# A change to a kernel

A Trainium2 kernel in raw Bass for eight cores. Each change is traced through the code before it is run; then its result is given, and at the end why.

## The inputs

The reference program's inputs, by name, type and shape, before any split over the cores:

~~~text
L0_attn_x: float32 [4, 4096, 1024]
L0_attn_w_down_q: float32 [512, 1024]
L0_attn_w_down_kv: float32 [512, 1024]
L0_attn_w_up_q: float32 [1024, 512]
L0_attn_w_up_k: float32 [1024, 512]
L0_attn_w_up_v: float32 [1024, 512]
L0_attn_w_out: float32 [1024, 1024]
L0_attn_ln_scale: float32 [1024]
L0_attn_ln_bias: float32 [1024]
L0_ffn_attention_mask: float32 [4, 1, 4096, 4096]
L0_ffn_position_ids: int32 [4, 4096]
L0_ffn_router_w: float32 [1024, 1]
L0_ffn_router_b: float32 [1]
L0_ffn_wq: float32 [1024, 1024]
L0_ffn_wk: float32 [1024, 1024]
L0_ffn_wv: float32 [1024, 1024]
L0_ffn_wo: float32 [1024, 1024]
L0_ffn_w1: float32 [1024, 4096]
L0_ffn_w2: float32 [4096, 1024]
L0_ffn_ln1: float32 [1024]
L0_ffn_ln2: float32 [1024]
~~~

## The kernel

This version passes the check below. Parts that the changes do not touch are left out, as marked.

~~~python
import numpy as np
import ml_dtypes
import concourse.bass as bass
import concourse.mybir as mybir
from concourse.bass_core_rust import IndirectOffsetOnAxis
F32 = mybir.dt.float32
BF16 = mybir.dt.bfloat16
I32 = mybir.dt.int32
AF = mybir.ActivationFunctionType
ALU = mybir.AluOpType
AXX = mybir.AxisListType.X
C0G = 0.7978845608028654
# ... lines 13 to 15 left out
S, SQ, D, C, F = 4096, 2048, 1024, 512, 4096
NP = 8
NT = S // 128
NQT = SQ // 128
NBLK = S // 512
NQB = SQ // 512
DC, CC = D // 128, C // 128
KSEL, KC = 512, 511
NKC = S // 128
NU = NP * NQB
NS = NU * NKC
# ... lines 27 to 32 stand in the diff
    t = np.arange(S, dtype=np.float64)[perm]
# ... lines 34 to 60 left out
CONST_SPECS = [
# ... lines 62 to 70 left out
        self.last = None
    def up(self, sem):
        self.n[sem.name] = self.n.get(sem.name, 0) + 1
        self.k += 1
        self.last = (sem, self.n[sem.name])
        return sem, 1
class Side:
    def __init__(self, head, ffn, proj, outp):
        self.head = head
        self.ffn, self.proj, self.outp = ffn, proj, outp
        self.pair, self.due, self.done = 0, [], -1
# ... lines 82 to 96 stand in the diff
                if end:
# ... lines 98 to 104 left out
    def units(self):
        while self.due:
# ... lines 107 to 112 stand in the diff
                yield from self.outp(u - (NU - NQB))
            self.done = u
    def run(self):
        for _ in self.head:
            yield
        while True:
            yield from self.units()
            ran = False
            for end in self.ffn:
                ran = True
                if end is None:
                    yield from self.fill()
                    continue
                yield
# ... lines 127 to 137 stand in the diff
                        if end:
                            break
                    else:
                        self.open.discard(p)
            if not ran:
                yield
    def step(self, i):
        self.now = i
        u, kc = divmod(i, NKC)
        if kc == 12 and u > 0:
            self.due.append(u - 1)
        next(self.steps)
        if i % (NQB * NKC) == NQB * NKC - 1:
# ... lines 151 to 169 stand in the diff
    "a_bh a_bt a_c a_ex a_fex a_fl a_h a_ht a_own a_r a_r1 a_rm a_sin a_th a_un a_zt dA0 dA1 dA2 dA3 dBS dBX "
# ... lines 171 to 177 stand in the diff
    def ein(name, shape, dt=F32):
# ... lines 179 to 184 left out
    wdq_t = ein("wdq_t", [D, C]); wdkv_t = ein("wdkv_t", [D, C])
    wuq_t = ein("wuq_t", [C, D]); wuk_t = ein("wuk_t", [C, D]); wuv_t = ein("wuv_t", [C, D])
    wo_t = ein("wo_t", [D, D])
    g2_in = ein("g2", [128, DC]); b2_in = ein("b2", [128, DC])
    rw_in = ein("rw", [D]); rb_in = ein("rb", [1])
# ... lines 190 to 192 left out
    cst = {nm: ein(nm, sh, dt) for nm, sh, dt in CONST_SPECS}
# ... lines 194 to 204 left out
    ckv = sb("ckv", [128, CC, S], BF16)
    cq = sb("cq", [128, CC, SQ], BF16)
# ... lines 207 to 212 left out
    r_q = sb("r_q", [128, 512], BF16)
    r_s = sb("r_s", [128, 512], BF16)
# ... lines 215 to 221 left out
    rln, r12, nmr, w_pm = (den[:, NT * k:NT * k + NT] for k in range(4))
# ... lines 223 to 229 left out
    idbf = sb("idbf", [128, 128], BF16)
# ... lines 231 to 233 left out
    before = sb("before", [32, 32], BF16)
    small = sb("small", [128, 7], F32)
    g2c = sb("g2c", [128, DC], F32)
    b2c = sb("b2c", [128, DC], F32)
    b2bf = sb("b2bf", [128, DC], BF16)
    vb = sb("vb", [128, 2 * CC], F32)
    rbc = sb("rbc", [128, 1], F32)
    mv = sb("mv", [128, NT, 2], F32)
# ... lines 242 to 252 left out
    stc = sb("stc", [128, 4, 8], F32)
    rm = sb("rm", [128, 4, 3], F32)
    FKB = 66
    FA = sb("FA", [128, FKB * 512], BF16)
    def fb(kb, n):
        return FA[:, int(kb * 512):int(kb * 512) + n]
    def ff(kb, n):
        return FA[:, int(kb * 512):int(kb * 512) + 2 * n].bitcast(F32)
    def fi(kb, n):
        return FA[:, int(kb * 512):int(kb * 512) + 2 * n].bitcast(I32)
    xb = [ff(kb, D) for kb in (0, 4, 8, 12, 56, 60)]
    hb_ = [fb(16 + 2 * j, D) for j in range(2)]
    ht = [fb(20 + 8 * j, DC * 512).rearrange("p (c t) -> p c t", c=DC) for j in range(2)]
    wdkv = fb(36, DC * C).rearrange("p (c o) -> p c o", c=DC)
    wdq = fb(44, DC * C).rearrange("p (c o) -> p c o", c=DC)
    rwb = ff(52, D)
    skv = pt.rearrange("p r q -> p (r q)").bitcast(F32).rearrange("p (c o) -> p c o", c=DC)
    sq = kt.rearrange("p a t -> p (a t)").bitcast(F32).rearrange("p (c o) -> p c o", c=DC)
    ukv, uq = (cq[:, 2 * k:2 * k + 2, :].rearrange("p a t -> p (a t)").rearrange("p (c o) -> p c o", c=DC) for k in range(2))
# ... lines 272 to 287 left out
    fcos, fsin = ff(24, 512), ff(26, 512)
# ... lines 289 to 293 left out
    hn = fb(60, D)
    th, tw, tz = ff(62, 512), ff(64, 512), fi(60, 512)
    tzf = ff(60, 512)
    fq = [fb(36 + 2 * j, 512) for j in range(2)]
    fk = [fb(37 + 2 * j, 512) for j in range(2)]
# ... lines 299 to 304 stand in the diff
    x1t = fb(28, DC * 512).rearrange("p (c t) -> p c t", c=DC)
    h1g = fb(36, 8 * 512).rearrange("p (c t) -> p c t", c=8)
    w1s = [fb(44 + 2 * j, DC * 128).rearrange("p (c f) -> p c f", c=DC) for j in range(4)]
# ... lines 308 to 317 left out
    e10, e5, e11 = small[:, 3:4], small[:, 4:5], small[:, 5:6]
    pcol1, invb, sgnb = small[:, 0:1], small[:, 1:2], small[:, 2:3]
    PS = nc.alloc_psum_tensor("PS", [128, 2048], F32).ap()
    PA = nc.alloc_psum_tensor("PA", [128, 512], F32).ap()
    PB = nc.alloc_psum_tensor("PB", [128, 512], F32).ap()
    PG = nc.alloc_psum_tensor("PG", [128, 1024], F32).ap()
    gb = [PG[:, 0:512], PG[:, 512:1024]]
    tpb = [PS[:, 0:512].bitcast(BF16), PS[:, 512:1024].bitcast(BF16)]
    cb = [PS[:, 1024:1536], PS[:, 1536:2048], PA, PB]
# ... lines 327 to 330 left out
    def unit(u):
        return u // NQB, u % NQB
    sem = {n: nc.alloc_semaphore(n) for n in SEMS}
# ... lines 334 to 339 stand in the diff
        def bank(key=None):
            k = t.k
            if k >= 2:
                e.wait_ge(sem["v_turn"], k - 1)
# ... lines 344 to 380 left out
                e.wait_ge(sem["dUB"], 48)
# ... lines 382 to 389 left out
        def outp(qb):
            e.wait_ge(sem["dWO"], 16)
            e.wait_ge(sem[f"dOT{qb % 2}"], 16 * (qb // 2 + 1))
            e.wait_ge(sem["v_ot"], NU - NQB + qb + 1)
            for c in range(4):
                for hb in range(2):
                    b = bank(("op", qb, c, hb))
                    for pr in range(NP):
                        src = ot[qb % 2][:, pr, c * 128:(c + 1) * 128] if pr < NP - 1 else o_buf(NU - NQB + qb)[:, c * 128:(c + 1) * 128]
# ... lines 399 to 403 left out
        def ffn():
# ... lines 405 to 447 left out
                e.wait_ge(sem["v_oh"], it + 1)
# ... lines 449 to 458 left out
            e.wait_ge(sem["v_dig"], 1)
# ... lines 460 to 470 left out
                e.wait_ge(sem["v_hn"], c + 1)
# ... lines 472 to 484 left out
                    e.wait_ge(sem["v_turn"], TURN[("hn", c)])
# ... lines 486 to 508 left out
            for fp in range(NP):
                for kc in range(4):
# ... lines 511 to 517 stand in the diff
                        yield True
                    yield None
                if fp + 1 < NP:
# ... lines 521 to 535 left out
                for kc in range(4):
# ... lines 537 to 539 left out
                    if kc == 1:
# ... lines 541 to 547 stand in the diff
                    b = bank(("fo", qn, c))
                    if c == 0:
                        e.wait_ge(sem[f"dWS{qn % 2}"], 160 + 16 * (qn // 2 + 1))
                        e.wait_ge(sem["v_fo"], NP)
                    for pr in range(NP):
                        m = e.matmul(b[:, 0:256], fo[:, pr, c * 128:(c + 1) * 128], wsl[qn % 2].rearrange("p (c o) -> p c o", c=DC)[:, pr, :],
                                     start=(pr == 0), stop=(pr == NP - 1))
                        if pr == 3:
# ... lines 556 to 562 stand in the diff
                    yield None
                b = bank(("x1t", c))
                e.wait_ge(sem["v_hn"], 4 + c + 1)
# ... lines 566 to 578 left out
                        e.wait_ge(sem["v_turn"], TURN[("x1t", 3)])
# ... lines 580 to 594 left out
                                e.wait_ge(sem["v_g"], 8 * g + (7 if f == 0 else 8))
# ... lines 596 to 600 left out
            for _ in range(FINAL_STEPS):
                yield None
        def head():
# ... lines 604 to 651 stand in the diff
                elif j == 1 and b2 < NQB:
                    for _ in q_turn(0, b2):
# ... lines 654 to 658 left out
        e.wait_ge(sem["a_ht"], NT)
        e.wait_ge(sem["a_c"], c_turns(NBLK - 1))
# ... lines 661 to 684 left out
        u, kc = divmod(i, NKC)
# ... lines 686 to 697 left out
    def tensor_av(e, q, cross):
        u, kc = divmod(4 * q, NKC)
# ... lines 700 to 709 left out
                e.wait_ge(sem["v_turn"], TURN[("v", p, kc // 4)])
        for k in range(kc, kc + 4):
            for low in range(2):
                h = low ^ cross
                r = slice(64 * low, 64 * low + 64)
                m = e.matmul(PB if h else PA, vt[r, p % 2, k, 64 * h:64 * h + 128], pt[r, k % RING, h * 512:(h + 1) * 512],
                             start=(k + cross == 0), stop=(k == NKC - 1 and cross == 1), skip_group_check=True)
        m.then_inc(sem["p_av" if cross else "p_al"], 1)
    def vector_prog(e):
# ... lines 719 to 725 stand in the diff
            return gb[t.k % 2]
        def own():
            e.wait_ge(*c.last)
        def rope(cos, sin, dst):
            b = turn()
            if not ropes[0]:
# ... lines 732 to 739 stand in the diff
            e.tensor_tensor(dst, r_q, cos, ALU.mult).then_inc(*c.up(sem["v_own"]))
            own()
            e.tensor_tensor(r_s, r_s, sin, ALU.mult).then_inc(*c.up(sem["v_own"]))
            own()
            e.tensor_tensor(dst, dst, r_s, ALU.add).then_inc(sem["v_rope"], 1)
            ropes[0] += 1
# ... lines 746 to 764 stand in the diff
            yield True
        def q_turn(p, tb):
# ... lines 767 to 775 left out
            e.tensor_copy(to[:, :, 0:3:2, :], b).then_inc(*t.up(sem["v_turn"]))
# ... lines 777 to 784 left out
        def head():
            for b2 in range(HEAD, NBLK):
                yield from k_turn(0, b2)
                yield from v_turn(0, b2)
        def quotient(u, k):
            if k == 0:
# ... lines 791 to 807 stand in the diff
                    e.wait_ge(sem["dBS"], 32 * BASES)
                if u >= NU - NQB + 2:
# ... lines 810 to 815 stand in the diff
                e.wait_ge(sem["a_bh"], j + 1)
                e.wait_ge(sem["a_bt"], j + 1)
                e.scalar_tensor_tensor(bs, bs, 1.0, den, ALU.add, ALU.mult).then_inc(sem["v_bs"], 1)
            elif k == 1:
                e.wait_ge(sem["v_bs"], 2 * j + 1)
                e.tensor_tensor(den, den, bs, ALU.mult).then_inc(sem["v_bs"], 1)
            elif k == 2:
                e.wait_ge(sem["v_bs"], 2 * j + 2)
                e.scalar_tensor_tensor(bx, den, 2.0, bx, ALU.mult, ALU.add).then_inc(sem["v_b"], 1)
# ... lines 825 to 836 left out
                    e.tensor_tensor(sg[:, h], b, sg[:, h], ALU.mult).then_inc(*t.up(sem["v_turn"]))
                    e.wait_ge(sem["v_turn"], t.k)
                    e.tensor_tensor(a[:, h], sg[:, h], a[:, h], ALU.add).then_inc(sem["v_y"], 1)
                    yield
        def ffn():
            lo, hi, st, thr, cnt, tmp, pas, nd = (tk[:, k:k + 1] for k in range(8))
            e.wait_ge(sem["v_wa"], 1)
            e.wait_ge(sem["p_c"], c_turns(NBLK - 1))
            e.wait_ge(sem["dCL"], 16 * NLATE)
            e.tensor_copy(tokf, tok).then_inc(*c.up(sem["v_own"]))
            e.tensor_reduce(tmp, w_all, AXX, ALU.max, apply_absolute_value=True).then_inc(*c.up(sem["v_own"]))
# ... lines 848 to 851 left out
            e.tensor_reduce(tmp, b[:, 0:128], AXX, ALU.max).then_inc(*t.up(sem["v_turn"]))
            e.wait_ge(sem["v_turn"], t.k)
            e.tensor_scalar(hi, tmp, 1.01, 1e-30, ALU.mult, ALU.add).then_inc(*c.up(sem["v_own"]))
            own()
            e.tensor_scalar(lo, hi, -1.0, None, ALU.mult).then_inc(*c.up(sem["v_own"]))
            yield True
            for r in range(ROUNDS):
                own()
                e.tensor_tensor(st, hi, lo, ALU.subtract).then_inc(*c.up(sem["v_own"]))
                own()
                e.tensor_scalar(st, st, 1.0 / (THR + 1), None, ALU.mult).then_inc(*c.up(sem["v_own"]))
                own()
                e.tensor_scalar(thrs, iota[:, 1:THR + 1], st, lo, ALU.mult, ALU.add).then_inc(*c.up(sem["v_own"]))
                own()
# ... lines 866 to 876 stand in the diff
                e.wait_ge(sem["v_turn"], t.k)
                e.tensor_scalar(tmp, pas, 1.0, None, ALU.add).then_inc(*c.up(sem["v_own"]))
                e.tensor_scalar(thr, pas, THR - 0.5, 1.0e30, ALU.is_ge, ALU.mult).then_inc(*c.up(sem["v_own"]))
                own()
                e.tensor_scalar(tmp, tmp, st, lo, ALU.mult, ALU.add).then_inc(*c.up(sem["v_own"]))
                own()
                e.tensor_tensor(tmp, tmp, thr, ALU.max).then_inc(*c.up(sem["v_own"]))
                own()
                e.tensor_tensor(hi, hi, tmp, ALU.min).then_inc(*c.up(sem["v_own"]))
                e.tensor_scalar(lo, pas, st, lo, ALU.mult, ALU.add).then_inc(*c.up(sem["v_own"]))
                yield True
            own()
            e.tensor_scalar(mhi, w_all, hi, None, ALU.is_ge).then_inc(*c.up(sem["v_own"]))
            e.tensor_scalar(mtmp, w_all, lo, None, ALU.is_ge).then_inc(*c.up(sem["v_own"]))
# ... lines 891 to 895 left out
            e.tensor_copy(crep, b[0:32, 0:128]).then_inc(*c.up(sem["v_own"]))
            e.tensor_reduce(tmp, b[:, 256:288], AXX, ALU.add).then_inc(*t.up(sem["v_turn"]))
            e.wait_ge(sem["v_turn"], t.k)
# ... lines 899 to 905 left out
            e.tensor_scalar(mtmp, b[:, 0:32], nd, None, ALU.is_le).then_inc(*t.up(sem["v_turn"]))
            e.wait_ge(sem["v_turn"], t.k)
            e.tensor_tensor(mtmp, mtmp, mtie, ALU.mult).then_inc(*c.up(sem["v_own"]))
# ... lines 909 to 916 left out
            e.tensor_copy(crep, b[0:32, 0:128]).then_inc(*t.up(sem["v_turn"]))
            e.wait_ge(sem["v_turn"], t.k)
# ... lines 919 to 923 left out
            e.scalar_tensor_tensor(rank, b[:, 0:32], 1.0 + KSEL, tokf, ALU.subtract, ALU.subtract).then_inc(*t.up(sem["v_turn"]))
            e.wait_ge(sem["v_turn"], t.k)
            e.tensor_tensor(rank, rank, msel, ALU.mult).then_inc(*c.up(sem["v_own"]))
            own()
            e.scalar_tensor_tensor(ridx, rank, float(KSEL), tokf, ALU.add, ALU.add).then_inc(*c.up(sem["v_own"]))
# ... lines 929 to 933 left out
                e.tensor_scalar(oh[it % 4], iota, ridx[:, it:it + 1], None, ALU.is_equal).then_inc(sem["v_oh"], 1)
# ... lines 935 to 945 left out
                              b[0:2, :].rearrange("d (g k i) -> d g k i", g=4, k=4)[:, :, k, :]).then_inc(*c.up(sem["v_own"]))
            own()
            e.tensor_copy(digits[0:2, :], b[0:2, :]).then_inc(*t.up(sem["v_turn"]))
            e.wait_ge(sem["v_turn"], t.k)
            e.tensor_scalar(padc, kpad[:, 0:1], -2.0 * S, 2.0 * S, ALU.mult, ALU.add).then_inc(sem["v_dig"], 1)
# ... lines 951 to 954 left out
            e.tensor_copy(self_, b[:, 0:8]).then_inc(*t.up(sem["v_turn"]))
            e.wait_ge(sem["v_turn"], t.k)
            e.wait_ge(sem["v_dig"], 1)
            e.tensor_scalar(self_[:, 3:8:4], self_[:, 3:8:4], padc, None, ALU.add).then_inc(*c.up(sem["v_own"]))
            own()
            e.tensor_copy(selc, self_).then_inc(sem["v_idx"], 1)
# ... lines 961 to 970 left out
                e.scalar_tensor_tensor(x, x, stc[:, k, 1:2], ln1b, ALU.subtract, ALU.mult).then_inc(*c.up(sem["v_own"]))
# ... lines 972 to 974 left out
                e.tensor_scalar(hn, x, stc[:, k, 3:4], None, ALU.mult).then_inc(sem["v_hn"], 1)
# ... lines 976 to 979 left out
                e.tensor_copy(hnt[:, :, k * 128:(k + 1) * 128], b.bitcast(BF16).rearrange("p (c t) -> p c t", c=DC)).then_inc(*t.up(sem["v_turn"]))
# ... lines 981 to 985 left out
            e.tensor_scalar(th, th, invb, None, ALU.mult).then_inc(*c.up(sem["v_own"]))
# ... lines 987 to 990 left out
                e.tensor_scalar(tw, th, 1.0 / TWO_PI, 0.5 + shift / TWO_PI, ALU.mult, ALU.add).then_inc(*c.up(sem["v_own"]))
                own()
                e.tensor_copy(tz, tw).then_inc(*c.up(sem["v_own"]))
                own()
                e.tensor_copy(tw, tz).then_inc(*c.up(sem["v_own"]))
                own()
                e.scalar_tensor_tensor(tw, tw, -TWO_PI, th, ALU.mult, ALU.add).then_inc(*c.up(sem["v_own"]))
                own()
                e.tensor_scalar(tw, tw, shift, None, ALU.add).then_inc(*c.up(sem["v_own"]))
# ... lines 1000 to 1040 left out
            for fp in range(NP):
# ... lines 1042 to 1059 left out
                yield False
# ... lines 1061 to 1067 stand in the diff
                b = turn()
                e.wait_ge(sem["a_fex"], 4 * fp + 4)
                e.reciprocal(ms[1][:, 0:512], b).then_inc(*t.up(sem["v_turn"]))
# ... lines 1071 to 1087 stand in the diff
            e.wait_ge(sem["v_turn"], t.k)
            for k in range(4):
# ... lines 1090 to 1098 stand in the diff
                    e.wait_ge(sem["a_rm"], 1)
                    e.wait_ge(sem["dL2"], 16)
                if k:
                    e.wait_ge(sem["p_turn"], TURN[("x1t", k - 1)])
                e.scalar_tensor_tensor(hn, x1[:, k, :], rm[:, k, 2:3], ln2b, ALU.mult, ALU.mult).then_inc(sem["v_hn"], 1)
# ... lines 1104 to 1113 left out
            for g in range(4):
# ... lines 1115 to 1135 left out
                for hb in range(2):
                    for k in range(4):
# ... lines 1138 to 1145 left out
                        o = x1[:, k, hb * 512:(hb + 1) * 512]
# ... lines 1147 to 1155 stand in the diff
                if k:
# ... lines 1157 to 1162 stand in the diff
            e.wait_ge(sem["v_pr"], 4)
            for _ in range(3):
                yield None
            for k in range(4):
                e.wait_ge(sem["a_zt"], k + 1)
# ... lines 1168 to 1176 stand in the diff
                    e.wait_ge(sem["v_z"], k + 1)
                yield None
        def mask_rows():
# ... lines 1180 to 1189 left out
            e.transpose(m2[part % 3][:, :, k, :], m1[n2 % 2][:, 512 * bh:512 * bh + 512].rearrange("p (b i) -> p b i", b=16)).then_inc(sem["v_mt"], 1)
# ... lines 1191 to 1208 stand in the diff
                if it >= 2:
# ... lines 1210 to 1213 left out
                e.bn_aggr(mv[:, it, :], bn[:, it % 2, :]).then_inc(sem["v_mv"], 1)
# ... lines 1215 to 1220 left out
            if it == NT:
# ... lines 1222 to 1230 left out
                e.wait_ge(sem["a_h"], NT)
# ... lines 1232 to 1234 left out
                e.tensor_copy(statt[:, :, 0], w_all).then_inc(*c.up(sem["v_own"]))
# ... lines 1236 to 1242 stand in the diff
                        pass
                elif j == 1 and b2 < NQB:
                    for _ in q_turn(0, b2):
                        pass
                elif j == 2:
                    for _ in v_turn(0, b2):
                        pass
# ... lines 1250 to 1262 stand in the diff
        c = Count()
# ... lines 1264 to 1284 left out
        def ffn():
# ... lines 1286 to 1315 left out
            for fp in range(NP):
# ... lines 1317 to 1328 left out
                else:
                    for _ in range(6):
# ... lines 1331 to 1342 stand in the diff
                    e.activation(rm[:, :, 2], rm[:, :, 2], AF.Exp, scale=-0.5).then_inc(sem["a_rm"], 1)
# ... lines 1344 to 1360 left out
                    yield from rest(3)
# ... lines 1362 to 1413 stand in the diff
                e.activation(rln, mv[:, :, 1], AF.Ln, bias=e5).then_inc(*c.up(sem["a_own"]))
                e.wait_ge(*c.last)
                e.activation(r1, rln, AF.Exp, scale=-0.5).then_inc(sem["a_r1"], 1)
                e.wait_ge(sem["a_r1"], 1)
                e.activation(rln, mv[:, :, 1], AF.Ln, bias=e11, scale=1.0 + 1e-6).then_inc(*c.up(sem["a_own"]))
# ... lines 1419 to 1458 left out
    def sync_prog(e):
        for it in range(NT):
            if it >= 6:
# ... lines 1462 to 1470 stand in the diff
                    e.dma_start(out=dst, in_=src).then_inc(sem["dCL"], 16)
        sync_base_in(e, 0)
        e.wait_ge(sem["p_c"], c_turns(NBLK - 1))
# ... lines 1474 to 1480 stand in the diff
                        e.wait_ge(sem["dBS"], 32 * (j + 1))
# ... lines 1482 to 1485 left out
            for part in range(8):
                if i == AT[("mt", part)]:
                    e.wait_ge(sem["v_mt"], 2 * (4 * (part // 2) + 3) + part % 2 + 1)
                    for g in range(4):
                        e.dma_start(out=mt_scr[part * 512:(part + 1) * 512, 128 * g:128 * g + 128].rearrange("(b i) q -> i b q", i=32),
                                    in_=m2[part % 3][32 * g:32 * g + 32].rearrange("i b k j -> i b (k j)")).then_inc(sem[f"dMT{part % 3}"], 16)
# ... lines 1492 to 1497 stand in the diff
            if i == AT["f"]:
                e.wait_ge(sem["v_turn"], TURN[("f", NP - 1)])
                e.dma_start(out=ln2b, in_=ln2_in.partition_broadcast(128)).then_inc(sem["dL2"], 16)
        e.wait_ge(sem["dZS"], 16 * 8)
        e.wait_ge(sem["dO0"], 16 * (NU - NQB) // 2)
        e.wait_ge(sem["dO1"], 16 * (NU - NQB) // 2)
# ... lines 1504 to 1533 left out
    def gpsimd_prog(e):
        c = Count()
        def own():
            e.wait_ge(*c.last)
        def gather(out, src, k, done, top=S):
            e.indirect_dma_start(out, None, src, IndirectOffsetOnAxis(selc[:, k:k + 1], 0), bounds_check=top - 1, oob_is_err=False).then_inc(sem[done], 16)
        e.memset(vt[:, :, :, 64:128], 1.0).then_inc(sem["g_vt"], 1)
# ... lines 1541 to 1551 stand in the diff
        for dst, src in ((wuk_b, wuk_t), (wuq_b, wuq_t), (wuv_b, wuv_t)):
            e.dma_start(out=dst, in_=src).then_inc(sem["dPC"], 16)
        e.wait_ge(sem["v_idx"], 1)
        e.memset(stc[:, 3, :], 0.0).then_inc(*c.up(sem["g_own"]))
# ... lines 1556 to 1698 left out
~~~

## The check

Each version is built for the chip and then run in the instruction-level simulator with its race detector on. The run must end, and the outputs must be finite and agree with the reference within bounds. A version can fail by a data race, a semaphore race, a deadlock, NaN or inf, wrong values, a read of memory that it has not written, or a refusal by the build. The simulator fills memory that was never written with NaN and refuses most reads of bytes that still belong to an earlier tile. The race detector takes semaphore waits and drains, with what follows from them, as order. Queue order serves between TensorE's matmuls and transposes, except in the row-tile case below; on another engine it does not order a compute instruction's write after an earlier compute instruction's read, whatever the distance. It also counts as data races, when nothing orders them, two engines on one PSUM bank and 32-partition quadrant, reads included; two matmuls from different row tiles of one tiling mode into one bank and quadrant; and two Pool instructions in which different Q7 cores both read or both write the same 16 partitions, the cores being counted from each operand's start partition. A wait on an engine's compute instruction covers its earlier compute instructions. Most reads of SBUF or PSUM bytes last written under another tensor's name are refused, padding included.

## Change 1, to the kernel above

~~~diff
--- before.py
+++ after.py
@@ -27,6 +27,7 @@
 HEAD = NBLK - 2
 RING = 8
 QUADS = NKC // 4
+PROJ_PACE = 5
 BIG = float(2 * S)
 SHUF = [i ^ 1 for i in range(32)]
 def host_constants(perm):
@@ -82,15 +83,18 @@
         self.left = {p: proj(p) for p in range(1, NP)}
         self.open = set(range(1, NP))
         self.ffn_open, self.spare = True, 0
-        self.now = 0
+        self.now, self.turns = 0, 0
         self.steps = self.run()
+    def may(self):
+        return self.turns * PROJ_PACE <= self.now % (NQB * NKC)
     def fill(self):
         if self.spare:
             self.spare -= 1
             return
         yield from self.units()
         p, n = self.pair + 1, 0
-        if p in self.open:
+        if p in self.open and self.may():
+            self.turns += 1
             for end in self.left[p]:
                 n += 1
                 yield
@@ -107,6 +111,7 @@
             u = self.due.pop(0)
             if u == NU - NQB:
                 for _ in self.ffn:
+                    print('flush',self.now)
                     yield
                 self.ffn_open = False
             if u >= NU - NQB:
@@ -127,11 +132,14 @@
                 if end:
                     break
             else:
+                self.ffn_open or print('x',end='')
+                if self.ffn_open: print('ffn end',self.now)
                 self.ffn_open = False
             for _ in range(1):
                 yield from self.units()
                 p = self.pair + 1
-                if p in self.open:
+                if p in self.open and self.may():
+                    self.turns += 1
                     for end in self.left[p]:
                         ran = True
                         yield
@@ -151,19 +159,24 @@
             while self.pair + 1 in self.open:
                 next(self.steps)
             self.pair += 1
+            self.turns = 0
     def finish(self):
         self.due.append(NU - 1)
         while self.done < NU - 1:
             next(self.steps)
-GATHER_STEPS = 12
+GATHER_STEPS = 16
 MASK_STEPS = 24
 POS_STEPS = 4
-FINAL_STEPS = 17
-BASE_AT = (12, 24)
+FINAL_STEPS = 29
+BASE_AT = (15, 26)
+BASE_OUT = (22, 31)
+QUOT_AT = (5, 6, 8, 9, 11, 12)
+X1_STEPS = 14
+RMS_STEPS = 12
 BASES = 2 * NQT
 THR = 32
 ROUNDS = 7
-ROUND_STEPS = 5
+ROUND_STEPS = 8
 NCONST = 4
 NLATE = 8
 SEMS = (
@@ -171,7 +184,7 @@
     "dC dL1 dL2 dMA0 dMA1 dMK dMT0 dMT1 dMT2 dO0 dO1 dOT0 dOT1 dPB dPC dPS dPW dRB dRW dSG0 dSG1 dST dSTW dTB dUA "
     "dUB dUK0 dUK1 dW10 dW11 dW12 dW13 dW20 dW21 dWD dWQ dCL dWO dWS0 dWS1 dX0 dX1 dX2 dX3 dX4 "
     "dX5 dXB dXS0 dXS1 dY0 dY1 dY2 dY3 dZS dZX0 dZX1 dZX2 dZX3 g_nb g_own g_vt p_al p_av p_c p_oh p_sc p_tp p_turn "
-    "p_vb v_b v_b2 v_bs v_dig v_fo v_g v_gw v_hn v_idx v_mt v_mv v_nh v_oh v_ot v_own v_pr "
+    "p_vb v_b v_b2 v_bs v_dig v_fo v_fr v_g v_gw v_hn v_idx v_mt v_mv v_nh v_oh v_ot v_own v_pr "
     "v_rm v_rope v_sc v_st v_tab v_tk v_turn v_u v_vb v_w v_wa v_y v_z ").split()
 def build_program():
     nc = bass.Bass("TRN2", target_bir_lowering=False, dynamic_dma_scratch_size=8192)
@@ -299,6 +312,7 @@
     fp_ = fb(40, 4 * 1024).rearrange("p (k q) -> p k q", k=4)
     ms = [ff(48, 1024), ff(60, 1024)]
     fot = ff(64, 512)
+    rtmp = ff(58, 512)
     fo = fb(52, NP * 512).rearrange("p (c t) -> p c t", c=NP)
     x1 = ff(0, 4 * D).rearrange("p (k o) -> p k o", k=4)
     ln2b = ff(24, D)
@@ -334,6 +348,10 @@
     TURN, ROPE, AT = {}, {}, {}
     def c_turns(b):
         return 0 if b < 0 else 4 * (b + 1) + 4 * min(b + 1, NQB)
+    def downs(b, j):
+        if b == 0:
+            return ([(0, 0), (0, 1), (0, 2), (0, 3)], [], [(1, 0), (1, 1)], [(1, 2), (1, 3)])[j]
+        return [(0, j), (1, j)] if b < NQB else [(0, j)]
     def tensor_prog(e):
         t = Count()
         ropes = [0]
@@ -511,7 +529,7 @@
                     for h in range(2):
                         b = bank()
                         if kc + h == 0:
-                            e.wait_ge(sem["v_turn"], TURN[("f", fp)])
+                            e.wait_ge(sem["v_fr"], 2 * fp + 2)
                         e.matmul(b, fk[fp % 2][64 * h:64 * h + 64, kc * 128:(kc + 1) * 128], fq[fp % 2][64 * h:64 * h + 64, :],
                                  start=True, stop=True).then_inc(*t.up(sem["p_turn"]))
                         TURN[("sc", fp, kc)] = t.k
@@ -541,7 +559,7 @@
                         yield False
                 m.then_inc(*t.up(sem["p_turn"]))
                 yield True
-            for _ in range(6):
+            for _ in range(X1_STEPS):
                 yield None
             for qn in range(4):
                 for c in range(4):
@@ -556,7 +574,7 @@
                             yield False
                     m.then_inc(*t.up(sem["p_turn"]))
                     yield True
-            for _ in range(8):
+            for _ in range(RMS_STEPS):
                 yield None
             for c in range(4):
                 for _ in range(2):
@@ -604,48 +622,52 @@
             for b2 in range(HEAD, NBLK):
                 yield from k_turn(0, b2)
                 yield from v_turn(0, b2)
+        def transposes(it):
+            e.wait_ge(sem["a_h"], it + 1)
+            if it >= 2:
+                e.wait_ge(sem["a_ht"], it - 1)
+            if it == 0:
+                e.wait_ge(sem["dC"], 16 * NCONST)
+            for dc in range(DC):
+                m = e.transpose(tpb[it % 2][:, dc * 128:(dc + 1) * 128], hb_[it % 2][:, dc * 128:(dc + 1) * 128], idbf)
+            m.then_inc(sem["p_tp"], 1)
+        def bias_products(row):
+            e.wait_ge(sem["a_un"], row + 1)
+            e.wait_ge(sem["v_b2"], 1)
+            for cs in range(CC):
+                for dc in range(DC):
+                    m = e.matmul(gb[1][:, 4 * row + cs:4 * row + cs + 1], (ukv, uq)[row][:, dc, cs * 128:(cs + 1) * 128], b2bf[:, dc:dc + 1],
+                                 start=(dc == 0), stop=(dc == DC - 1))
+            m.then_inc(sem["p_vb"], 1)
         nc_ = 0
         for it in range(NT + 4):
             tb, j = divmod(it, 4)
-            if it < NT:
-                e.wait_ge(sem["a_h"], it + 1)
-                if it >= 2:
-                    e.wait_ge(sem["a_ht"], it - 1)
-                if it == 0:
-                    e.wait_ge(sem["dC"], 16 * NCONST)
-                for dc in range(DC):
-                    m = e.transpose(tpb[it % 2][:, dc * 128:(dc + 1) * 128], hb_[it % 2][:, dc * 128:(dc + 1) * 128], idbf)
-                m.then_inc(sem["p_tp"], 1)
-            if it == 3:
-                e.wait_ge(sem["a_un"], 2)
-                e.wait_ge(sem["v_b2"], 1)
-                for row, w in ((0, ukv), (1, uq)):
-                    for cs in range(CC):
-                        for dc in range(DC):
-                            m = e.matmul(cb[3][:, 4 * row + cs:4 * row + cs + 1], w[:, dc, cs * 128:(cs + 1) * 128], b2bf[:, dc:dc + 1],
-                                         start=(dc == 0), stop=(dc == DC - 1))
-                m.then_inc(sem["p_vb"], 1)
+            if it == 8:
+                bias_products(1)
+            if it < NT and tb != 1:
+                transposes(it)
             b1 = tb - 1
             if 0 <= b1 < NBLK:
                 e.wait_ge(sem["a_ht"], 4 * (b1 + 1))
-                for w, on in ((wdkv, True), (wdq, b1 < NQB)):
-                    if not on:
-                        continue
-                    if nc_ < 2:
-                        e.wait_ge(sem["v_gw"], nc_ + 1)
-                    if nc_ == 3:
-                        e.wait_ge(sem["v_vb"], 1)
+                for row, o in downs(b1, j):
+                    if nc_ in (0, 4):
+                        e.wait_ge(sem["v_gw"], 1 + nc_ // 4)
                     if nc_ >= 4:
                         e.wait_ge(sem["a_c"], nc_ - 3)
                     for dc in range(DC):
-                        m = e.matmul(cb[nc_ % 4], w[:, dc, j * 128:(j + 1) * 128], ht[b1 % 2][:, dc, :], start=(dc == 0), stop=(dc == DC - 1))
+                        m = e.matmul(cb[nc_ % 4], (wdkv, wdq)[row][:, dc, o * 128:(o + 1) * 128], ht[b1 % 2][:, dc, :], start=(dc == 0), stop=(dc == DC - 1))
                     m.then_inc(sem["p_c"], 1)
                     nc_ += 1
+            if it == 5:
+                bias_products(0)
+            if tb == 1:
+                transposes(it)
             b2 = tb - 2
             if 0 <= b2 < HEAD:
                 e.wait_ge(sem["a_c"], c_turns(b2))
                 if b2 + j == 0:
                     e.wait_ge(sem["dUA"], 48)
+                    e.wait_ge(sem["v_vb"], 2)
                 if j == 0:
                     for _ in k_turn(0, b2):
                         pass
@@ -719,7 +741,7 @@
         c = Count()
         t = Count()
         ropes = [0]
-        frope = []
+        frope = [0]
         masks = [0]
         def turn():
             e.wait_ge(sem["p_turn"], t.k + 1)
@@ -732,8 +754,8 @@
                 e.wait_ge(sem["dTB"], 32)
             if ropes[0]:
                 e.wait_ge(sem["v_rope"], ropes[0])
-            if frope:
-                e.wait_ge(sem["v_turn"], frope[-1])
+            if frope[0]:
+                e.wait_ge(sem["v_fr"], frope[0])
             e.tensor_copy(r_q, b).then_inc(*t.up(sem["v_turn"]))
             e.wait_ge(sem["v_turn"], t.k)
             e.stream_shuffle(r_s.bitcast(I32), r_q.bitcast(I32), SHUF).then_inc(*c.up(sem["v_own"]))
@@ -746,19 +768,19 @@
         def ffn_rope(dst, fp):
             b = turn()
             e.wait_ge(sem["v_rope"], ropes[0])
-            if frope:
-                e.wait_ge(sem["v_turn"], frope[-1])
+            if frope[0]:
+                e.wait_ge(sem["v_fr"], frope[0])
             if fp >= 2:
                 e.wait_ge(sem["v_fo"], fp - 1)
-            e.tensor_copy(r_q, b).then_inc(*c.up(sem["v_own"]))
-            own()
+            e.tensor_copy(r_q, b).then_inc(*t.up(sem["v_turn"]))
+            e.wait_ge(sem["v_turn"], t.k)
             e.stream_shuffle(r_s.bitcast(I32), r_q.bitcast(I32), SHUF).then_inc(*c.up(sem["v_own"]))
             e.tensor_tensor(fot, r_q, fcos, ALU.mult).then_inc(*c.up(sem["v_own"]))
             own()
-            e.tensor_tensor(b, r_s, fsin, ALU.mult).then_inc(*c.up(sem["v_own"]))
+            e.tensor_tensor(rtmp, r_s, fsin, ALU.mult).then_inc(*c.up(sem["v_own"]))
             own()
-            e.tensor_tensor(dst, fot, b, ALU.add).then_inc(*t.up(sem["v_turn"]))
-            frope.append(t.k)
+            e.tensor_tensor(dst, fot, rtmp, ALU.add).then_inc(sem["v_fr"], 1)
+            frope[0] += 1
         def k_turn(p, tb):
             yield False
             rope(ctab[:, tb * 512:(tb + 1) * 512], stab[:, tb * 512:(tb + 1) * 512], kt[:, p % 2, tb * 512:(tb + 1) * 512])
@@ -791,17 +813,19 @@
                 e.wait_ge(sem["a_fl"], u + 1)
                 e.wait_ge(sem["v_b"], min(BASES, 2 * u + 2))
                 e.transpose(den[64:128, :], osa[64:128, :]).then_inc(*c.up(sem["v_own"]))
+            elif k == 1:
                 e.transpose(den[0:64, :], osb[0:64, :]).then_inc(*c.up(sem["v_own"]))
-            elif k == 1:
+            elif k == 2:
                 own()
                 e.reciprocal(dinv[64:128, :], den[64:128, 0:512:32]).then_inc(*c.up(sem["v_own"]))
                 e.reciprocal(dinv[0:64, :], den[0:64, 0:512:32]).then_inc(*c.up(sem["v_own"]))
                 own()
                 e.tensor_copy(dswp[0:64, :], dinv[64:128, :]).then_inc(*c.up(sem["v_own"]))
                 e.tensor_copy(dswp[64:128, :], dinv[0:64, :]).then_inc(*c.up(sem["v_own"]))
+            elif k == 3:
                 own()
                 e.transpose(den.rearrange("p (b j) -> p b j", j=32), dswp.unsqueeze(2).broadcast_to([128, 16, 32])).then_inc(*c.up(sem["v_own"]))
-            elif k == 2:
+            elif k == 4:
                 if 1 <= u <= NU - NQB:
                     e.wait_ge(sem[f"dO{(u - 1) % 2}"], 16 * ((u - 1) // 2 + 1))
                 if u == NU - NQB + 1:
@@ -810,6 +834,7 @@
                     e.wait_ge(sem["p_turn"], TURN[("op", u - (NU - NQB) - 2, 3, 1)])
                 own()
                 e.tensor_tensor(o_buf(u)[0:64, :], osa[0:64, :], den[0:64, :], ALU.mult).then_inc(*c.up(sem["v_own"]))
+            elif k == 5:
                 e.tensor_tensor(o_buf(u)[64:128, :], osb[64:128, :], den[64:128, :], ALU.mult).then_inc(sem["v_ot"], 1)
         def base(j, k):
             if k == 0:
@@ -866,11 +891,12 @@
                 e.tensor_tensor(pas32, w_all.unsqueeze(1).broadcast_to([128, THR, NT]),
                                 thrs.unsqueeze(2).broadcast_to([128, THR, NT]), ALU.is_ge).then_inc(*c.up(sem["v_own"]))
                 yield None
+                yield None
                 own()
                 e.tensor_reduce(flags, pas32, AXX, ALU.add).then_inc(*c.up(sem["v_own"]))
                 own()
                 e.tensor_copy(cntb, flags).then_inc(sem["v_tk"], 1)
-                for _ in range(ROUND_STEPS - 1):
+                for _ in range(ROUND_STEPS - 2):
                     yield None
                 b = turn()
                 e.tensor_scalar(flags, b[:, 0:THR], float(KSEL), 0.0, ALU.is_ge, ALU.add, accum_out=pas).then_inc(*t.up(sem["v_turn"]))
@@ -1061,7 +1087,7 @@
                 b = turn()
                 if fp:
                     e.wait_ge(sem["v_fo"], fp)
-                e.wait_ge(sem["v_turn"], frope[-1])
+                e.wait_ge(sem["v_fr"], frope[0])
                 e.tensor_copy(fot, b).then_inc(*t.up(sem["v_turn"]))
                 yield True
                 yield False
@@ -1071,17 +1097,18 @@
                 e.wait_ge(sem["v_turn"], t.k)
                 e.tensor_tensor(fo[:, fp, :], fot, ms[1][:, 0:512], ALU.mult).then_inc(sem["v_fo"], 1)
                 yield True
-            for _ in range(6):
-                yield None
+            for n in range(X1_STEPS):
+                kk = n - (X1_STEPS - 6)
+                if kk == 0:
+                    e.wait_ge(sem["dXB"], 16 * 4)
+                if 0 <= kk < 4:
+                    e.tensor_scalar(x1[:, kk, :], x1[:, kk, :], stc[:, kk, 1:2], stc[:, kk, 2:3], ALU.subtract, ALU.mult).then_inc(*c.up(sem["v_own"]))
+                yield None
+            own()
             for n in range(16):
                 qn, k = n // 4, n % 4
                 yield False
                 b = turn()
-                if n == 0:
-                    e.wait_ge(sem["dXB"], 16 * 4)
-                    for kk in range(4):
-                        e.tensor_scalar(x1[:, kk, :], x1[:, kk, :], stc[:, kk, 1:2], stc[:, kk, 2:3], ALU.subtract, ALU.mult).then_inc(*c.up(sem["v_own"]))
-                    own()
                 o = x1[:, k, qn * 256:(qn + 1) * 256]
                 e.tensor_tensor(o, o, b[:, 0:256], ALU.add).then_inc(*t.up(sem["v_turn"]))
                 yield True
@@ -1090,9 +1117,10 @@
                 if k:
                     own()
                 e.scalar_tensor_tensor(hn, x1[:, k, :], 1.0, x1[:, k, :], ALU.mult, ALU.mult, accum_out=rm[:, k, 0:1]).then_inc(*c.up(sem["v_own"]))
+                yield None
             own()
             e.tensor_scalar(rm[:, :, 1], rm[:, :, 0], 1.0 / D, 1e-6, ALU.mult, ALU.add).then_inc(sem["v_rm"], 1)
-            for _ in range(8):
+            for _ in range(RMS_STEPS - 4):
                 yield None
             for k in range(4):
                 if k == 0:
@@ -1147,9 +1175,9 @@
                         e.scalar_tensor_tensor(o, b, 0.5, o, ALU.mult, ALU.add).then_inc(*t.up(sem["v_turn"]))
                         yield True
             e.wait_ge(sem["v_turn"], t.k)
-            for k in range(4):
-                e.tensor_scalar(x1[:, k, :], x1[:, k, :], stc[:, k, 0:1], None, ALU.mult).then_inc(*c.up(sem["v_own"]))
-            for _ in range(6):
+            for k in range(6):
+                if k < 4:
+                    e.tensor_scalar(x1[:, k, :], x1[:, k, :], stc[:, k, 0:1], None, ALU.mult).then_inc(*c.up(sem["v_own"]))
                 yield None
             for k in range(4):
                 e.wait_ge(sem[f"dZX{k}"], 16)
@@ -1157,6 +1185,7 @@
                     e.wait_ge(sem["v_pr"], k)
                 own()
                 e.tensor_scalar(zt, zx[k], stc[:, k, 1:2], stc[:, k, 2:3], ALU.subtract, ALU.mult).then_inc(*c.up(sem["v_own"]))
+                yield None
                 own()
                 e.scalar_tensor_tensor(x1[:, k, :], zt, stc[:, k, 4:5], x1[:, k, :], ALU.mult, ALU.add).then_inc(sem["v_pr"], 1)
                 yield None
@@ -1168,9 +1197,11 @@
                 e.scalar_tensor_tensor(zs[k], zs[k], 1.0, x1[:, k, :], ALU.add, ALU.mult).then_inc(*c.up(sem["v_own"]))
                 own()
                 e.tensor_scalar(zt, zx[k], stc[:, k, 1:2], stc[:, k, 2:3], ALU.subtract, ALU.mult).then_inc(*c.up(sem["v_own"]))
+                yield None
                 e.tensor_scalar(zs[k], zs[k], 0.5, None, ALU.mult).then_inc(*c.up(sem["v_own"]))
                 own()
                 e.tensor_tensor(zt, zt, zs[k], ALU.mult).then_inc(*c.up(sem["v_own"]))
+                yield None
                 own()
                 e.tensor_tensor(zx[k], zx[k], zt, ALU.add).then_inc(sem["v_z"], 1)
                 if k < 3:
@@ -1191,18 +1222,16 @@
             masks[0] += 1
             if k == 3:
                 AT[("mt", part)] = side.now
-        e.wait_ge(sem["dC"], 16 * NCONST)
-        e.tensor_copy(b2bf, b2c).then_inc(sem["v_b2"], 1)
         for it in range(NT + 4):
-            if it in (2, 3):
-                e.wait_ge(sem["dWD" if it == 2 else "dWQ"], 16)
-                st, w = ((skv, wdkv), (sq, wdq))[it - 2]
+            if it == 3:
+                e.wait_ge(sem["dC"], 16 * NCONST)
+                e.tensor_copy(b2bf, b2c).then_inc(sem["v_b2"], 1)
+            if it in (4, 7):
+                e.wait_ge(sem["dWD" if it == 4 else "dWQ"], 16)
+                st, w = ((skv, wdkv), (sq, wdq))[it // 5]
                 for dc in range(DC):
                     m = e.tensor_scalar(w[:, dc, :], st[:, dc, :], g2c[:, dc:dc + 1], None, ALU.mult)
                 m.then_inc(sem["v_gw"], 1)
-            if it == 5:
-                e.wait_ge(sem["p_vb"], 1)
-                e.tensor_copy(vb, cb[3][:, 0:2 * CC]).then_inc(sem["v_vb"], 1)
             if it < NT:
                 x = xb[it % 6]
                 e.wait_ge(sem[f"dX{it % 6}"], 16 * (it // 6 + 1))
@@ -1236,7 +1265,11 @@
                 e.tensor_copy(statt[:, :, 1], mv[:, :, 0]).then_inc(*c.up(sem["v_own"]))
                 e.tensor_copy(statt[:, :, 2], r1).then_inc(*c.up(sem["v_own"]))
                 e.tensor_copy(statt[:, :, 3], r13).then_inc(*c.up(sem["v_own"]))
-            b2, j = divmod(it - 10, 4)
+            if it in (6, 9):
+                row = it // 9
+                e.wait_ge(sem["p_vb"], row + 1)
+                e.tensor_copy(vb[:, 4 * row:4 * row + 4], gb[1][:, 4 * row:4 * row + 4]).then_inc(sem["v_vb"], 1)
+            b2, j = divmod(it - 11, 4)
             if 0 <= b2 < HEAD:
                 if j == 0:
                     for _ in k_turn(0, b2):
@@ -1250,13 +1283,13 @@
         side = Side(head(), ffn(), proj, outp)
         for i in range(NS):
             u, kc = divmod(i, NKC)
-            if u and 4 <= kc < 7:
-                quotient(u - 1, kc - 4)
+            if u and kc in QUOT_AT:
+                quotient(u - 1, QUOT_AT.index(kc))
             for h in range(2):
-                if 2 * u + h < BASES and 1 <= kc - BASE_AT[h] <= 3:
-                    base(2 * u + h, kc - BASE_AT[h] - 1)
+                if 2 * u + h < BASES and kc - BASE_AT[h] in (1, 3, 5):
+                    base(2 * u + h, (kc - BASE_AT[h]) // 2)
             side.step(i)
-        for k in range(3):
+        for k in range(len(QUOT_AT)):
             quotient(NU - 1, k)
         side.finish()
     def scalar_prog(e):
@@ -1331,12 +1364,12 @@
                         yield None
                 yield from rest(2)
                 yield from rest(2)
-            for _ in range(6):
+            for _ in range(X1_STEPS):
                 yield None
             for _ in range(16):
                 yield from rest(2)
-            for n in range(8):
-                if n == 2:
+            for n in range(RMS_STEPS):
+                if n == 6:
                     e.wait_ge(sem["v_rm"], 1)
                     e.activation(rm[:, :, 2], rm[:, :, 1], AF.Ln).then_inc(*c.up(sem["a_own"]))
                     e.wait_ge(*c.last)
@@ -1362,52 +1395,62 @@
             for _ in range(6):
                 yield None
             for k in range(4):
+                yield None
                 e.wait_ge(sem["v_pr"], k + 1)
                 e.activation(zs[k], x1[:, k, :], AF.Tanh, scale=0.5).then_inc(sem["a_zt"], 1)
                 yield None
-            for _ in range(7):
-                yield None
-        for dst, src in ((small, cst["c_small"]), (g2c, g2_in), (b2c, b2_in), (idbf, cst["c_idbf"])):
+            for _ in range(15):
+                yield None
+        e.dma_start(out=rwb, in_=rw_in.partition_broadcast(128)).then_inc(sem["dRW"], 16)
+        for dst, src in ((small, cst["c_small"]), (idbf, cst["c_idbf"]), (g2c, g2_in), (b2c, b2_in)):
             e.dma_start(out=dst, in_=src).then_inc(sem["dC"], 16)
-        e.dma_start(out=rwb, in_=rw_in.partition_broadcast(128)).then_inc(sem["dRW"], 16)
         e.dma_start(out=rbc, in_=rb_in.partition_broadcast(128)).then_inc(sem["dRB"], 16)
         e.wait_ge(sem["dC"], 16 * NCONST)
+        def rstd(it):
+            e.wait_ge(sem["v_mv"], it + 1)
+            e.activation(rln[:, it:it + 1], mv[:, it, 1:2], AF.Ln, bias=e10, scale=1.0 + 1e-5).then_inc(*c.up(sem["a_own"]))
+            e.wait_ge(*c.last)
+            e.activation(r12[:, it:it + 1], rln[:, it:it + 1], AF.Exp, scale=-0.5).then_inc(sem["a_r"], 1)
+        def normed(k):
+            e.wait_ge(sem["g_nb"], k + 1)
+            if k >= 2:
+                e.wait_ge(sem["p_tp"], k - 1)
+            e.activation(hb_[k % 2], xb[k % 6], AF.Identity, bias=nmr[:, k:k + 1], scale=r12[:, k:k + 1]).then_inc(sem["a_h"], 1)
+        def turned(k):
+            tb, jj = divmod(k, 4)
+            e.wait_ge(sem["p_tp"], k + 1)
+            if jj == 0 and tb >= 2:
+                e.wait_ge(sem["p_c"], c_turns(tb - 2))
+            e.activation(ht[tb % 2][:, :, jj * 128:(jj + 1) * 128], tpb[k % 2].rearrange("p (c t) -> p c t", c=DC), AF.Copy).then_inc(sem["a_ht"], 1)
+        down_at = {6 + 4 * b + j: downs(b, j) for b in range(NBLK) for j in range(4)}
+        down_at[6], down_at[7] = downs(0, 0)[0:2], downs(0, 0)[2:4]
         nc_ = 0
         for it in range(NT + 6):
-            if it < NT:
-                e.wait_ge(sem["v_mv"], it + 1)
-                e.activation(rln[:, it:it + 1], mv[:, it, 1:2], AF.Ln, bias=e10, scale=1.0 + 1e-5).then_inc(*c.up(sem["a_own"]))
-                e.wait_ge(*c.last)
-                e.activation(r12[:, it:it + 1], rln[:, it:it + 1], AF.Exp, scale=-0.5).then_inc(sem["a_r"], 1)
-            if it in (2, 3):
-                e.wait_ge(sem["dWD" if it == 2 else "dWQ"], 16)
-                st, w = ((skv, ukv), (sq, uq))[it - 2]
-                e.activation(w, st, AF.Copy).then_inc(sem["a_un"], 1)
-            if it == 4:
+            if it <= 3:
+                rstd(it)
+            if 1 <= it <= NT:
+                normed(it - 1)
+            if 1 <= it <= 4:
+                turned(it - 1)
+            if 4 <= it < NT:
+                rstd(it)
+            if 6 <= it <= NT + 1:
+                turned(it - 2)
+            b1 = (it - 6) // 4
+            if it == 7:
                 for dst, src in ((ctab, cst["c_ctab"]), (stab, cst["c_stab"])):
                     e.dma_start(out=dst, in_=src).then_inc(sem["dTB"], 16)
-            if 1 <= it <= NT:
-                k = it - 1
-                e.wait_ge(sem["g_nb"], k + 1)
-                if k >= 2:
-                    e.wait_ge(sem["p_tp"], k - 1)
-                e.activation(hb_[k % 2], xb[k % 6], AF.Identity, bias=nmr[:, k:k + 1], scale=r12[:, k:k + 1]).then_inc(sem["a_h"], 1)
-            if 2 <= it <= NT + 1:
-                k = it - 2
-                tb, jj = divmod(k, 4)
-                e.wait_ge(sem["p_tp"], k + 1)
-                if jj == 0 and tb >= 2:
-                    e.wait_ge(sem["p_c"], c_turns(tb - 2))
-                e.activation(ht[tb % 2][:, :, jj * 128:(jj + 1) * 128], tpb[k % 2].rearrange("p (c t) -> p c t", c=DC), AF.Copy).then_inc(sem["a_ht"], 1)
-            b1, j = divmod(it - 6, 4)
-            if 0 <= b1 < NBLK:
-                if nc_ == 0:
-                    e.wait_ge(sem["v_vb"], 1)
-                for dst, col, on in ((ckv, j, True), (cq, CC + j, b1 < NQB)):
-                    if on:
-                        e.wait_ge(sem["p_c"], nc_ + 1)
-                        e.activation(dst[:, j, b1 * 512:(b1 + 1) * 512], cb[nc_ % 4], AF.Identity, bias=vb[:, col:col + 1]).then_inc(sem["a_c"], 1)
-                        nc_ += 1
+            for row, o in down_at.get(it, ()):
+                if nc_ in (0, 4):
+                    e.wait_ge(sem["v_vb"], 1 + nc_ // 4)
+                e.wait_ge(sem["p_c"], nc_ + 1)
+                e.activation((ckv, cq)[row][:, o, b1 * 512:(b1 + 1) * 512], cb[nc_ % 4], AF.Identity,
+                             bias=vb[:, CC * row + o:CC * row + o + 1]).then_inc(sem["a_c"], 1)
+                nc_ += 1
+            if it in (4, 7):
+                e.wait_ge(sem["dWD" if it == 4 else "dWQ"], 16)
+                st, w = ((skv, ukv), (sq, uq))[it // 5]
+                e.activation(w, st, AF.Copy).then_inc(sem["a_un"], 1)
             if it == NT:
                 e.wait_ge(sem["v_mv"], NT)
                 e.wait_ge(sem["a_r"], NT)
@@ -1462,9 +1505,9 @@
                 e.wait_ge(sem["v_w"], it - 5)
                 e.wait_ge(sem["a_h"], it - 5)
             e.dma_start(out=xb[it % 6], in_=x_in[it * 128:(it + 1) * 128, :]).then_inc(sem[f"dX{it % 6}"], 16)
-            if it in (1, 3):
-                st, w = ((skv, wdkv_t), (sq, wdq_t))[it // 2]
-                e.dma_start(out=st, in_=w.rearrange("(c p) o -> p c o", p=128)).then_inc(sem["dWQ" if it == 3 else "dWD"], 16)
+            if it in (3, 5):
+                st, w = ((skv, wdkv_t), (sq, wdq_t))[it // 4]
+                e.dma_start(out=st, in_=w.rearrange("(c p) o -> p c o", p=128)).then_inc(sem["dWQ" if it == 5 else "dWD"], 16)
             if it == 12:
                 for dst, src in ((upper, cst["c_upper"]), (ones, cst["c_ones"]), (kpad, cst["c_kpad"]), (before, cst["c_before"]),
                                  (tok, cst["c_tok"]), (pos, pos_in), (tokhl, cst["c_tokhl"]), (iota, cst["c_iota"])):
@@ -1474,7 +1517,7 @@
         e.dma_start(out=ln1b, in_=ln1_in.partition_broadcast(128)).then_inc(sem["dL1"], 16)
         for i in range(NS):
             u, kc = divmod(i, NKC)
-            for j, k0 in ((2 * u, BASE_AT[0] + 4), (2 * u + 1, BASE_AT[1] + 4)):
+            for j, k0 in ((2 * u, BASE_OUT[0]), (2 * u + 1, BASE_OUT[1])):
                 if kc == k0 and 0 <= j < BASES:
                     sync_base_out(e, j)
                     if j + 1 < BASES:
@@ -1492,6 +1535,7 @@
             if i == AT["hn"]:
                 e.wait_ge(sem["dST"], 16 * 4)
                 e.dma_start(out=pos_scr.rearrange("(k p) -> p k", p=128), in_=stc[:, :, 5], allow_slow_non_contiguous=True).then_inc(sem["dPS"], 16)
+            if i == AT["hn"] + 8:
                 e.wait_ge(sem["dPS"], 16)
                 e.wait_ge(sem["dSTW"], 16)
                 e.dma_start(out=th, in_=pos_scr.partition_broadcast(128)).then_inc(sem["dPB"], 16)
@@ -1541,11 +1585,9 @@
         for it in range(NT):
             e.wait_ge(sem["a_r"], it + 1)
             e.tensor_scalar(nmr[:, it:it + 1], mv[:, it, 0:1], r12[:, it:it + 1], -1.0, ALU.mult, ALU.mult).then_inc(sem["g_nb"], 1)
-            if it not in (3, 16):
+            if it not in (6, 16):
                 continue
-            p, up = (0, sem["dUA"]) if it == 3 else (1, sem["dUB"])
-            if p == 0:
-                e.wait_ge(sem["dWQ"], 16)
+            p, up = (0, sem["dUA"]) if it == 6 else (1, sem["dUB"])
             e.dma_start(out=wk[:, p], in_=wuk_t[:, p * 128:(p + 1) * 128].rearrange("(c p) o -> p c o", p=128)).then_inc(up, 16)
             e.dma_start(out=wq[:, p], in_=wuq_t[:, p * 128:(p + 1) * 128].rearrange("(c p) o -> p c o", p=128)).then_inc(up, 16)
             e.dma_start(out=wv[:, p], in_=wuv_t[:, p * 128:(p + 1) * 128].rearrange("(c p) o -> p c o", p=128)).then_inc(up, 16)
~~~

### Trace

1. Hunks in order.
 - `PROJ_PACE`, `Side.turns`, `may()`: paces projection turns. The two prints run at build time only.
 - Step constants `GATHER_STEPS`, `FINAL_STEPS`, `BASE_AT`, `BASE_OUT`, `QUOT_AT`, `X1_STEPS`, `RMS_STEPS`, `ROUND_STEPS`.
 - New semaphore `v_fr`, new buffer `rtmp` at `ff(58, 512)`, new function `downs`.
 - Tensor: the score wait moves from `v_turn` to `v_fr`. The head gets `transposes` and `bias_products` into `gb[1]`, with reordered `cb` groups.
 - Vector: `rope`/`ffn_rope` (`r_q`, `r_s`, `fot`, `rtmp`, `v_turn`, `v_fr`), the split `quotient`, the earlier `x1` scaling, the RMS and final yields, the head order.
 - Scalar: `rstd`, `normed`, `turned`, `down_at`, constant DMA order, yield counts.
 - Sync: weight loads at `it` 3 and 5, base outputs, the `th` load at `AT["hn"] + 8`. Gpsimd: weight loads at `it` 6, with the `dWQ` wait dropped.

2. Pacing. Can `while self.pair + 1 in self.open: next(self.steps)` spin for ever? It runs when `now % 128` is 127, so `may()` holds for `turns` up to 25. A pair has 8 key blocks, 8 value blocks and 4 query blocks, 20 turns, plus one attempt that exhausts the generator. That attempt is made with `turns` = 20, and 100 <= 127. `self.turns = 0` then resets it. The decisions use only `now` and shared counts, so the engines pick the same turn order. Closed.

3. Yield counts across engines.
 - Rounds: vector gives 1 + 1 + (8 - 2) = 8, equal to `ROUND_STEPS`.
 - RMS: vector gives 4 + (12 - 4) = 12; tensor and scalar give 12.
 - Before `x1`: 14 in all three.
 - Final part: vector gives 6 + 4*2 + 3 + 4*3 = 29; scalar gives 6 + 4*2 + 15 = 29; tensor gives `FINAL_STEPS` = 29. They agree.

4. Head: down products. `downs(0, j)` gives 4, 0, 2, 2 groups. Scalar's `down_at[6]` and `[7]` take the first four in pairs, and `[8]` and `[9]` take two each, in the same order. At tensor `it` = 4 four groups fill `cb[0..3]` after `v_gw` >= 1. At `it` = 6, `nc_` = 4 waits for `v_gw` >= 2 and `a_c` >= 1. Scalar reaches `a_c` 1 at its `it` 6 after `turned(4)`, which needs `p_tp` 5 from tensor `it` 4, and after `v_vb` 1, which needs `p_vb` 1 from tensor `it` 5. No cycle there.

5. Head: `gb[1]` and the aliases. Does `bias_products(1)` touch the bank while vector still reads row 0? It waits for `a_un` >= 2. Scalar makes that increment at `it` 7, after its own `v_vb` >= 1 wait at `it` 6, so vector's read is over. The second start flag clears bits, not data, as the Trainium skill's PSUM page says, and row 0 has already been evacuated. The first `k_turn` waits for `v_vb` >= 2. `ukv` and `uq` lie in `cq`; the first `cq` write is `nc_` = 4, behind scalar's `v_vb` >= 2, hence behind both bias products. At `it` 8 scalar's wait for `v_vb` 2 is met by vector's copy out of `gb[1]`, which needs tensor's `bias_products(1)`, issued before `transposes(8)`. This closes.

6. `quotient` in six parts. The transposes at k = 0 and 1 are followed by `own()` at k = 2. The last increment may by then belong to other vector work, and a wait on a later instruction covers the earlier ones. The k = 5 product reads `den` rows made at k = 3, after the `own()` at k = 4. `v_ot` for u - 1 comes at kc 12, before `side.step` of that step appends the unit. Base parts fall at kc 16, 18, 20 and 27, 29, 31; outputs at 22 and 31. The vector base at 31 is issued before its `side.step(31)`. Closed as far as printed.

7. `rtmp`. `ff(58, 512)` covers kb 58 and 59. `fo = fb(52, NP * 512)` covers kb 52 to 59, so `rtmp` is the place of `fo[:, 6]` and `fo[:, 7]`. Is live output overwritten? The ropes for fp = 7 stand under `if fp + 1 < NP` during fp = 6, before that trip's `fo[:, 6, :]` write. Vector waits for `v_fr` >= `frope[0]` before copying `fot`, which orders the last `rtmp` read before that write. Consecutive ropes are separated by the `v_fr` wait at entry, which also covers `fot`, `r_q` and `r_s`. The first rope has no predecessor and writes `rtmp` before reading it. All operands are SBUF and start at partition 0. Closed.

8. What `v_turn` means after `ffn_rope`. Before, the final instruction `e.tensor_tensor(dst, fot, b, ALU.add).then_inc(*t.up(sem["v_turn"]))` carried the turn, so reaching it covered the reads of `fcos` and `fsin`. Now the first one does: `e.tensor_copy(r_q, b).then_inc(*t.up(sem["v_turn"]))`. The `fcos` read into `fot`, the `fsin` read into `rtmp` and the final add all come later, and the final add raises `v_fr`. Every waiter on an f turn therefore needs a look.

9. Waiters on `TURN[("f", ...)]`. The tensor score wait was moved to `v_fr` >= `2 * fp + 2`: 2 at fp = 0, 8 at fp = 3, 16 at fp = 7, two ropes for each `fp`. That one is right. `bank()` needs only the bank's release, which the copy now gives after the sole PSUM read. The sync queue has another:
 `if i == AT["f"]: e.wait_ge(sem["v_turn"], TURN[("f", NP - 1)])`, then `e.dma_start(out=ln2b, in_=ln2_in.partition_broadcast(128))`.
 The diff leaves this alone.

10. Bytes: `ln2b = ff(24, D)` takes 2 * 1024 bf16 elements, kb 24 to 27. `fcos, fsin = ff(24, 512), ff(26, 512)` take kb 24 to 25 and 26 to 27. The DMA overwrites exactly both tables. The last reader is the second rope of fp = 7.

11. Does that wait still reach past the reads? The recorded value was what the scores of fp formerly waited for, hence the number of the last rope's turn. When `v_turn` reaches it now, only the `r_q` copy is known complete. `e.tensor_tensor(fot, r_q, fcos, ALU.mult)` and `e.tensor_tensor(rtmp, r_s, fsin, ALU.mult)` follow on vector, after a wait on that same `v_turn` value. A wait on a compute instruction covers earlier compute instructions of the engine, not later ones.

12. Could another sync wait close it? The lines setting `AT["f"]` and `TURN[("f", fp)]` are left out. In the printed loop, base-output waits concern base parts that vector issues before `side.step` of the same i, so those at or before the rope's step do not cover the rope. The mask output waits on `v_mt`, nothing about ropes. No printed sync line mentions `v_fr` or `v_fo`. Vector's `dL2` wait orders later `ln2b` reads after the DMA, the opposite direction. So vector's reads of `fcos` and `fsin` and the DMA's write are unordered.

13. Remaining places. The `th` load now sits at `AT["hn"] + 8`, while vector's wait for it is in left-out lines. A base-output wait in between could in principle form a cycle; the printed lines do not decide it. The early `x1` scaling waits for `dXB` first, and `own()` precedes the additions. The dropped `dWQ` wait before the `wk` load concerns storage whose definition is left out. The final-part yields leave the `own()` calls in place.

14. Weighing. The head, the pacing and `rtmp` close. The `th` load remains only a possibility of deadlock. The firm fault is the `ln2b` load, still keyed to a turn count that now signals the copy into `r_q`. The race detector judges by waits, so it needs no unlucky timing. The forecast is a data race between the sync DMA into `ln2b` and vector's reads of `fcos`/`fsin` in the last FFN rope.

Verdict before the run: it fails with a data race (chance of passing: 10 in 100).

### Result

The version failed with a data race.

~~~text
RaceCondition: Single-core race (core 0)
READ(FA) without proper synchronization with prior op WRITE(FA) that updates dL2 to 16, but this READ only waited on dL2 >= 0. The prior op is SDMA packets on HWDGE queue of SP (qSPDynamicHW) engines 0,1,2,3,4,5,6,7,8,9,10,11,12,13,14,15 (#166 on engine 0).
Prior Instruction I-20644 :  SP DMACopy out=[dt.float32@FA_set+6144:[[16896, 128], [1, 1024]]] in=[dt.float32@ln2_set:[[0, 128], [1, 1024]]] queue=qSPDynamicHW mode=Copy oob_is_err=True cce_op=AluOpType.bypass single_packet=False ant_dge_precooked=True  update:S[dL2]+=16
Current Instruction I-14841 : DVE TensorTensor out=[dt.float32@FA_set+16384:[[16896, 128], [1, 512]]] in=[dt.bfloat16@r_q_set:[[512, 128], [1, 512]], dt.float32@FA_set+6144:[[16896, 128], [1, 512]]] op=AluOpType.mult  update:S[v_own]++1
~~~

## Trying a fix

Steps 9 to 12 found this fault. The WRITE is the `ln2b` DMA that raises `dL2`; the READ at FA_set+6144, kb 24, is `fcos` in `ffn_rope`, its output at 16384 being `fot`. The DMA needs the sixteenth `v_fr`; the tensor wait already uses that semaphore.

~~~diff
--- before.py
+++ after.py
@@ -1541,5 +1541,5 @@
                 e.dma_start(out=th, in_=pos_scr.partition_broadcast(128)).then_inc(sem["dPB"], 16)
             if i == AT["f"]:
-                e.wait_ge(sem["v_turn"], TURN[("f", NP - 1)])
+                e.wait_ge(sem["v_fr"], 2 * NP)
                 e.dma_start(out=ln2b, in_=ln2_in.partition_broadcast(128)).then_inc(sem["dL2"], 16)
         e.wait_ge(sem["dZS"], 16 * 8)
~~~

Two ropes for each of the eight `fp` raise `v_fr` to 16, and the last add follows both table reads, so the DMA is ordered after them. The final add needs only earlier vector work, so the wait should bring no cycle. The reported rope lies after the moved `th` load, which speaks against a deadlock there. The later split final steps and the left-out users of kb 58 and 59 could still hide a second fault. Chance of passing: 79 in 100.

The patched version passed the check.

The pass confirms that waiting for the sixteenth `v_fr` orders the `ln2b` load; it proves no left-out line and no other hunk alone, and the patched version was not run on a chip. It cures the fault. The load again follows the last rope's final add, as before the change, while the early release of the bank stays. It waits through that one add, which reads neither table. Putting `v_turn` back on the add would also order it, but would undo that release.

## Why change 1 failed

The deciding rule, from the section on the check: a wait on an engine's compute instruction covers its earlier compute instructions. It promises nothing about later ones. In the earlier kernel the final add carried `v_turn`, after both table reads; that protected the same sync line.

On a chip the result could be wrong: the Trainium skill's architecture page calls unsynced concurrent access a real hazard, and here late reads would take `ln2b` weights for cosines. Chip timing: not run.

The trace in hindsight. Steps 8 to 11 decided it, and they hold. One count is false, without effect on the forecast: step 1 speaks of two prints, but the diff adds three (`'flush'`, `'x'` and `'ffn end'`). Step 11 inferred which turn `TURN[("f", fp)]` records, and step 12 rested on the left-out line that sets `AT["f"]`; the result agrees with both. Step 7's claim that the fp = 7 ropes come before the fp = 6 `fo` write leaned on left-out vector lines. Step 13's doubt about the `th` load does not block the check: the patched version keeps those lines and passed.

To carry over. When a change moves a semaphore's increment to an earlier instruction, as `v_turn` here, find every waiter on it on every queue, and check which later reads or writes, such as the reads of `fcos` and `fsin`, that waiter relied on.
